# A change to a kernel

A Trainium2 kernel in raw Bass. Each change is traced through the code before it is run; then its result is given, and at the end why.

## The inputs

From the reference program:

~~~python
kernel_name = 'mk_macaron_d1_jaxref_r8_251d3d'
~~~

The reference program's inputs, by name, type and shape:

~~~text
L0_attn_x: float32 [4, 1024, 128]
L0_attn_w_attn: float32 [384, 128]
L0_attn_b_attn: float32 [384]
L0_attn_la_attn: float32 [32, 128]
L0_attn_lb_attn: float32 [384, 32]
L0_attn_w_proj: float32 [128, 128]
L0_attn_b_proj: float32 [128]
L0_attn_la_proj: float32 [32, 128]
L0_attn_lb_proj: float32 [128, 32]
L0_ffn_wg_red: float32 [16, 128]
L0_ffn_wg: float32 [8, 16]
L0_ffn_w1: float32 [8, 128, 512]
L0_ffn_b1: float32 [8, 512]
L0_ffn_w2: float32 [8, 512, 128]
L0_ffn_b2: float32 [8, 128]
~~~

## The kernel

This version passes the check below. Parts that the changes do not touch are left out, as marked.

~~~python
from contextlib import ExitStack
import concourse.bass as bass
from concourse import mybir
P = 128
ALU = mybir.AluOpType
ACT = mybir.ActivationFunctionType
F32 = mybir.dt.float32
BF16 = mybir.dt.bfloat16
I32 = mybir.dt.int32
U32 = mybir.dt.uint32
AX_X = mybir.AxisListType.X
LN_EPS = 1e-5
# ... lines 13 to 16 left out
LOWEST = -3.0e38
HEADS = 16
G4 = 4
DMA = 16
Q_PARTS = (0, 0, 0, 1, 1, 1, 2)
K_PARTS = (0, 1, 2, 0, 1, 2, 0)
STACK_RUNS = 3
def macaron_kernel(nc, x, w_attn, b_attn, la_attn, lb_attn, w_proj, b_proj, la_proj, lb_proj,
                   wg_red, wg, w1, b1, w2, b2, out):
    B, T, C = x.shape
    N = B * T
    NT = N // P
    NG = NT // G4
    E, _, F = w1.shape
    FK = F // P
    GD = wg.shape[1]
    R = la_attn.shape[0]
    NS = NT + E - 1
    HD = C // HEADS
    SCALE = float(HD) ** -0.5
    QUADS = HEADS // 4
    QT = T // P
    CW = 512
    NCH = T // CW
    DIAG = CW // P
    SR = len(Q_PARTS) * HD
# ... lines 43 to 63 stand in the diff
            return ctx.enter_context(nc.sbuf_tensor(name, shape, dt))
        def sem(name):
            return ctx.enter_context(nc.semaphore(name))
        def dram(name, shape, dt):
            return nc.dram_tensor(name, shape, dt, kind="Internal").ap()
        ps = ctx.enter_context(nc.psum_tensor("ps", [P, 8, 512], F32))
        x_sb = sb("x_sb", [P, NT, C], F32)
        z_sb = sb("z_sb", [P, NT, C], F32)
        zT = sb("zT", [P, N], F32)
        w1_sb = sb("w1_sb", [P, E, F + FK], F32)
        w2_sb = sb("w2_sb", [P, E, FK, C], F32)
        b2_rows = sb("b2_rows", [P, E * C], BF16)
        w_all = sb("w_all", [P, 4 * C], F32)
        wgate = sb("wgate", [P, E], F32)
        b_qkv = sb("b_qkv", [P, 3], F32)
        bv_all = sb("bv_all", [P, C], F32)
        bp_all = sb("bp_all", [P, C], F32)
# ... lines 81 to 87 stand in the diff
        stats = sb("stats", [P, NT, 6], F32)
        lnw = sb("lnw", [P, 6, NT], F32)
        mean = sb("mean", [P, NT], F32)
        rstd = sb("rstd", [P, NT], F32)
        logit = sb("logit", [P, NT, E], F32)
        gtmp = sb("gtmp", [P, NT, E], F32)
        slot_of = sb("slot_of", [P, NT, E], F32)
        gexp = sb("gexp", [P, NT, E], F32)
        gmax = sb("gmax", [P, 3, NT], F32)
        score = sb("score", [P, NT], F32)
        onehot = sb("onehot", [P, NT, E], BF16)
        scanA = sb("scanA", [P, NT // 2 + NT, E], F32)
        scanB = sb("scanB", [P, NT // 2 + NT, E], F32)
# ... lines 101 to 109 left out
        AW = 2 * (4 * 2 * T // 2) + 4 * QT * P + PRING * 4 * CW + 384
        arena = sb("arena", [P, AW], F32)
        def carve(at, words):
            assert at + words <= AW
            return arena[:, at:at + words], at + words
        gath, at = carve(0, NT * C)
        xin, at = carve(at, 4 * C)
        xs, at = carve(at, 2 * P)
        w1_now, at = carve(at, 2 * (F + FK))
        hT, at = carve(at, 2 * F)
        yr, at = carve(at, 4 * C)
# ... lines 121 to 126 left out
        q_stk, at = carve(0, 4 * 2 * T // 2)
        k_stk, at = carve(at, 4 * 2 * T // 2)
        v_aug, at = carve(at, 4 * QT * P)
        prob, _ = carve(at, PRING * 4 * CW)
        vf, at = carve(at, 2 * CW)
        rf, at = carve(at, 2 * CW)
        parts, at = carve(at, 2 * 3 * CW)
        q_stk = q_stk.bitcast(BF16).rearrange("p (s r t) -> p s r t", s=4, r=2)
        k_stk = k_stk.bitcast(BF16).rearrange("p (s r t) -> p s r t", s=4, r=2)
        v_aug = v_aug.rearrange("p (s j h d) -> p s j h d", s=4, j=QT, h=4)
        prob = prob.rearrange("p (s g h n) -> p s g h n", s=PRING, g=2, h=2)
        vf = vf.rearrange("p (r n) -> p r n", r=2)
        rf = rf.rearrange("p (r n) -> p r n", r=2)
        parts = parts.bitcast(BF16).rearrange("p (b r s n) -> p b r s n", b=2, r=2, s=3)
# ... lines 141 to 147 stand in the diff
        nm_parts = sb("nm_parts", [4 * QT, 3, P], BF16)
        wattn_in, at = carve(at, 3 * C)
        la_in, at = carve(at, C)
        lb_in, at = carve(at, 3 * R)
        wproj_in, at = carve(at, C)
        lap_in, at = carve(at, C)
        lbp_in, at = carve(at, R)
        lbT, at = carve(at, 4 * C)
        wattn_in = wattn_in.rearrange("p (j c) -> p j c", j=3)
        lb_in = lb_in.rearrange("p (j r) -> p j r", j=3)
        la_in, lap_in, lbT = la_in[0:R], lap_in[0:R], lbT[0:R]
        wgred_in = sb("wgred_in", [GD, C], F32)
        wg_in = sb("wg_in", [E, GD], F32)
# ... lines 161 to 165 left out
        BF_W = E * C // P
# ... lines 167 to 169 left out
        slots = dram("slots", [NS * P, C], F32)
        yslots = dram("yslots", [NS * P, C], F32)
        bias_d = dram("bias_d", [3, E * C], BF16)
        stack_d = dram("stack_d", [2, HEADS, SR, N], BF16)
        nm_d = dram("nm_d", [3, 4 * QT, P], BF16)
# ... lines 175 to 182 left out
                step(s, s % 4, s // 4)
            with eng.Fori(FIRST // 4, LAST // 4) as turn:
                for r in range(4):
                    step(turn * 4 + r, r, turn)
            for s in range(LAST, TILE_STEPS):
                step(s, s % 4, s // 4)
        def runs(s, lag):
            return not isinstance(s, int) or 0 <= s - lag < NS
        def later(s, lag):
            return not isinstance(s, int) or s - lag >= 0
        def per_ring(r):
            return (NS - r + 3) // 4
        x_in = [sem(f"x_in{g}") for g in range(4)]
# ... lines 196 to 202 stand in the diff
        bias_split = sem("bias_split")
        z_ready, zt_put, zt_got = sem("z_ready"), sem("zt_put"), sem("zt_got")
        logits_done, gate_sub, gate_exp, onehot_done, counted, pos_done = (
            sem(n) for n in ("logits_done", "gate_sub", "gate_exp", "onehot_done", "counted", "pos_done"))
        scattered = sem("scattered")
        slot_in = [sem(f"slot_in{r}") for r in range(4)]
        xt_put, xt_got, w1_got, up_done, gelu_done, down_done, y_got = (
            sem(n) for n in ("xt_put", "xt_got", "w1_got", "up_done", "gelu_done", "down_done", "y_got"))
        y_out = [sem(f"y_out{r}") for r in range(4)]
        gathered = [sem(f"gathered{g}") for g in range(4)]
        moe_added, out_done = sem("moe_added"), sem("out_done")
        SMALL_LOADS = 9
        wt_put, wt_got = sem("wt_put"), sem("wt_got")
        qk_put, v32_got, hi_got, rest_got, mid_got, parts_done = (
            sem(n) for n in ("qk_put", "v32_got", "hi_got", "rest_got", "mid_got", "parts_done"))
        qk_out = [[sem(f"q_out{b}"), sem(f"k_out{b}")] for b in range(2)]
        v_mul, v_got, k_ones, v_ones = sem("v_mul"), sem("v_got"), sem("k_ones"), sem("v_ones")
        stack_in = [sem(f"stack_in{s}") for s in range(4)]
        quad_free, vaug_in = sem("quad_free"), sem("vaug_in")
        max_mul, max_free, max_done = sem("max_mul"), sem("max_free"), sem("max_done")
        nm_pool, nm_done, nm_out, nm_in = sem("nm_pool"), sem("nm_done"), sem("nm_out"), sem("nm_in")
        score_mul = [sem("score_mulA"), sem("score_mulB")]
        exp_done = [sem("exp_doneA"), sem("exp_doneB")]
        causal_done, prob_free, sums_got, turned, rden_done = (
            sem(n) for n in ("causal_done", "prob_free", "sums_got", "turned", "rden_done"))
# ... lines 228 to 234 stand in the diff
            with eng.Fori(0, B - 1) as b:
                for r in range(QUADS):
                    quad(b, r, b * QUADS + r)
            for r in range(QUADS):
                quad(B - 1, r, (B - 1) * QUADS + r)
        BATCH_STEPS = QUADS * NSTEP
        def score_steps(eng, step, head, tail):
            def at(b, g):
                q, t = divmod(g, NSTEP)
                step(b, q, b * QUADS + q, t)
            for g in range(head):
                at(0, g)
            with eng.Fori(0, B - 1) as b:
                for g in range(head, head + BATCH_STEPS):
                    at(b, g)
            for g in range(head, BATCH_STEPS + tail):
# ... lines 251 to 270 stand in the diff
                for w in range(2):
                    eng.wait_ge(qk_out[b][w], n // 2 * OUT_RUN)
        def attention_sp(sp):
            rows = stack_d.rearrange("w h (d k) n -> w (h d) k n", d=HD)
            def store(n):
                for w in range(2):
                    sp.wait_ge(parts_done, n * 2 + (w + 1))
                    cols = slice(n * CW, (n + 1) * CW)
                    for k0, blocks, src in (((0, 3, parts[:, n % 2, w, 0:1, :].broadcast_to([P, 3, CW])),
                                             (3, 3, parts[:, n % 2, w, 1:2, :].broadcast_to([P, 3, CW])),
                                             (6, 1, parts[:, n % 2, w, 2:3, :])),
                                            ((0, 3, parts[:, n % 2, w, :, :]), (3, 3, parts[:, n % 2, w, :, :]), (6, 1, parts[:, n % 2, w, 0:1, :])))[w]:
                        sp.dma_start(rows[w, :, k0:k0 + blocks, cols], src).then_inc(qk_out[n % 2][w], DMA)
            def load_stack(b, r, u):
                sp.wait_ge(quad_free, u + 1)
                for w, stk in ((0, q_stk), (1, k_stk)):
                    for half in range(2):
                        src = stack_d[w, 4 * r + half:4 * r + half + 3:2, :, bass.ds(b * T, T)].rearrange("h s t -> s h t")
                        sp.dma_start(stk[64 * half:64 * half + SR, r, :, :], src).then_inc(stack_in[r], DMA)
            def pass_maxima(r, u):
# ... lines 291 to 295 left out
                rows = nm_d.rearrange("s (g h i) q -> h s g (i q)", g=2, h=2)
                for half in range(2):
                    sp.dma_start(q_stk[64 * half + SR:64 * half + KR, r, :, :], rows[half]).then_inc(nm_in, DMA)
            for n in range(NCH):
                store(n)
            stored(sp, NCH)
# ... lines 302 to 304 left out
            for n in range(NCH, NQK):
                store(n)
            stored(sp, NQK)
            pass_maxima(0, 0)
            def quad(b, r, u):
                if real(u + 2):
                    load_stack(b + (r + 2) // QUADS, (r + 2) % QUADS, u + 2)
                if real(u + 1):
                    pass_maxima((r + 1) % QUADS, u + 1)
            quads(sp, quad)
        def attention_pool(pool):
            pool.wait_ge(moe_added, NT)
            pool.memset(k_stk[:], 1.0).then_inc(k_ones, 1)
            pool.wait_ge(z_ready, 2 * NG)
            for g in range(NG):
                xg = x_sb[:, G4 * g:G4 * (g + 1), :]
                pool.tensor_tensor(xg, xg, bp_all[:].unsqueeze(1).broadcast_to([P, G4, C]), ALU.add).then_inc(bias_added, 1)
            pool.wait_ge(v_got, NG)
            pool.wait_ge(v_ones, 1)
            def values(b, r, u):
                pool.wait_ge(quad_free, u + 1)
                pool.sem_inc(passed_pool, 1)
                pool.tensor_copy(v_aug[:, r, :, :, 0:HD],
                                 v_all[:, bass.ds(b * QT, QT), r * 4 * HD:(r + 1) * 4 * HD].rearrange("p j (h d) -> p j h d", h=4)).then_inc(vaug_in, 1)
            values(0, 0, 0)
            def split_maxima(u):
                pool.wait_ge(max_free, turn_item(u) + 3)
                if not first(u):
                    pool.wait_ge(nm_out, u * DMA)
                pool.sem_inc(passed_pool, 1)
                pool.tensor_copy(nm_parts[:, 0, :], nm[:, 0, :]).then_inc(nm_pool, 1)
                pool.wait_ge(nm_pool, u * 3 + 1)
                pool.tensor_tensor(nm[:, 1, :], nm[:, 0, :], nm_parts[:, 0, :], ALU.subtract).then_inc(nm_pool, 1)
                pool.wait_ge(nm_pool, u * 3 + 2)
                pool.sem_inc(passed_pool, 1)
                pool.tensor_copy(nm_parts[:, 1, :], nm[:, 1, :]).then_inc(nm_pool, 1)
                pool.wait_ge(nm_pool, u * 3 + 3)
                pool.tensor_tensor(nm_parts[:, 2, :], nm[:, 1, :], nm_parts[:, 1, :], ALU.subtract).then_inc(nm_done, 1)
            split_maxima(0)
            def quad(b, r, u):
# ... lines 345 to 351 stand in the diff
                            pool.wait_ge(exp_done[g], u * NSTEP + (t + 1))
                            pool.sem_inc(passed_pool, 1)
                            tri = prob[:, t % PRING, g, :, 0:P]
                            pool.affine_select(out=tri, in_=tri, compare_op=ALU.is_ge, fill=0.0, base=0,
                                               pattern=[[0, 2], [1, P]], channel_multiplier=-1).then_inc(causal_done, 1)
            quads(pool, quad)
        def attention_act(act):
            act.wait_ge(small_in, SMALL_LOADS * DMA)
            for n in range(NQK):
                for w in range(2):
                    act.wait_ge(qk_put, n * 2 + (w + 1))
                    if n > 0:
                        act.wait_ge(rest_got, n * 2 + (w - 1))
# ... lines 365 to 372 left out
            stored(act, NQK)
            def take_sums(u, c):
                act.wait_ge(prob_free, u * NSTEP + (PRING + (DIAG, NSTEP)[c]))
                act.copy(yraw[:, c, :], ps[:, PV_BANK[c], :]).then_inc(sums_got, 1)
            def step(b, q, u, t):
                n = width(t)
                if real(u):
                    for g in range(2):
                        act.wait_ge(score_mul[g], u * NSTEP + (t + 1))
                        act.wait_ge(prob_free, u * NSTEP + (t + 1))
                        act.activation(prob[:, t % PRING, g, :, 0:n], ps[:, 2 * g:2 * g + 2, 0:n], ACT.Exp,
                                       scale=SCALE).then_inc(exp_done[g], 1)
                if t == 0 and real(u - 1):
                    take_sums(u - 1, 1)
                if t == DIAG and real(u):
# ... lines 388 to 392 left out
        def prepare_attention(v, put, own):
# ... lines 394 to 398 left out
            v.scalar_tensor_tensor(out=w_all[:], in0=ps[:, 6, :], scalar=LORA_SCALE, in1=w_all[:],
                                   op0=ALU.mult, op1=ALU.add).then_inc(wt_got, 1)
        def take_values(v, half):
            for g in range(2 * half, 2 * half + 2):
                v.wait_ge(v_mul, g + 1)
                v.tensor_tensor(v_all[:, G4 * g:G4 * (g + 1), :], ps[:, 4 + g % 2, :].rearrange("p (a c) -> p a c", a=G4),
                                bv_all[:].unsqueeze(1).broadcast_to([P, G4, C]), ALU.add).then_inc(v_got, 1)
        def attention_dve(v, moments, normalise):
            def qk_rest(n):
                for w in range(2):
                    v.wait_ge(hi_got, n * 2 + (w + 1))
                    if n > 0:
                        v.wait_ge(parts_done, n * 2 + (w - 1))
                    v.tensor_tensor(rf[:, w, :], vf[:, w, :], parts[:, n % 2, w, 0, :], ALU.subtract).then_inc(rest_got, 1)
            def qk_low(n):
# ... lines 414 to 435 stand in the diff
                v.tensor_tensor(both, both, mx0[:, :, DIAG:], ALU.max).then_inc(max_done, 1)
            def negate_maxima(u, r):
                if not first(u):
# ... lines 439 to 444 stand in the diff
                sums = ps[:, PV_BANK[c], :].rearrange("p (a h d) -> p a h d", a=DIAG, h=4)
                v.reciprocal(rden[:, c], sums[:, :, :, HD]).then_inc(rden_done, 1)
                v.wait_ge(rden_done, u * NCH + (c + 1))
                t0 = (b + (q - r) // QUADS) * QT + DIAG * c
                v.tensor_tensor(z_sb[:, bass.ds(t0, DIAG), r * 4 * HD:(r + 1) * 4 * HD].rearrange("p a (h d) -> p a h d", h=4),
                                sums[:, :, :, 0:HD], rden[:, c].unsqueeze(3).broadcast_to([P, DIAG, 4, HD]), ALU.mult).then_inc(pv_free[c], 1)
# ... lines 451 to 475 stand in the diff
                    divide(b, q, u, 0)
            score_steps(v, step, 4, 4)
            v.wait_ge(bias_added, NG)
            for g in range(NG):
                v.wait_ge(proj_mul, g + 1)
                xg = x_sb[:, G4 * g:G4 * (g + 1), :]
                v.tensor_tensor(xg, ps[:, 2 + g % 2, :].rearrange("p (a c) -> p a c", a=G4), xg, ALU.add).then_inc(proj_sum, 1)
                if g % 2:
                    v.wait_ge(proj_sum, g + 1)
                    moments(2, g // 2)
                    if g > 1:
                        normalise(2, g // 2 - 1)
        def attention_pe_weights(pe):
# ... lines 489 to 496 left out
            pe.matmul(ps[:, 6, 0:3 * C], la_in[:], lbT[:, 0:3 * C], start=True, stop=True)
            pe.matmul(ps[:, 6, 3 * C:], lap_in[:], lbT[:, 3 * C:], start=True, stop=True).then_inc(wt_put, 1)
        def attention_pe(pe):
            pe.wait_ge(wt_got, 2)
            pe.sem_inc(quad_free, 4)
            pe.sem_inc(max_free, 2)
            for c in range(NCH):
                pe.sem_inc(pv_free[c], 1)
            pe.sem_inc(prob_free, PRING)
            def value(g):
                pe.wait_ge(zt_got, NG + g + 1)
                if g >= 2:
                    pe.wait_ge(v_got, g - 1)
                for a in range(G4):
                    t = G4 * g + a
                    mm = pe.matmul(ps[:, 4 + g % 2, a * C:(a + 1) * C], zT[:, t * P:(t + 1) * P], w_all[:, 2 * C:3 * C], start=True, stop=True)
                mm.then_inc(v_mul, 1)
            for g in transposes(pe, 1):
                if g >= 2:
                    value(g - 2)
            value(NG - 2)
            value(NG - 1)
            def project(n):
                for w in range(2):
# ... lines 521 to 539 stand in the diff
                if t == 0 and g == 0:
                    pe.wait_ge(nm_in, (u + 1) * 2 * DMA)
                if not (isinstance(u, int) and u == 0 and t == 0):
                    pe.wait_ge(exp_done[g], u * NSTEP + t)
                for hh in range(2):
                    rows = slice(64 * hh, 64 * hh + KR)
                    mm = pe.matmul(ps[:, 2 * g + hh, 0:n], k_stk[rows, r, g, j * P:(j + 1) * P],
                                   q_stk[rows, r, g, (c + 1) * CW - n:(c + 1) * CW], start=True, stop=True)
                mm.then_inc(score_mul[g], 1)
            def weigh(u, r, t):
                c, j = STEPS[t]
                n = width(t)
                for g in range(2):
                    pe.wait_ge(exp_done[g], u * NSTEP + (t + 1))
                if diag(t):
                    d = sum(diag(s) for s in range(t + 1))
                    pe.wait_ge(causal_done, u * 2 * NDIAG + 2 * d)
                if t == 0:
                    pe.wait_ge(vaug_in, u + 1)
                if j == 0:
                    pe.wait_ge(pv_free[c], u + 1)
                for h in range(4):
                    mm = pe.matmul(ps[32 * h:32 * h + 32, PV_BANK[c], CW - n:CW], v_aug[:, r, j, h, :],
                                   prob[:, t % PRING, h // 2, h % 2, 0:n], start=(j == 0), stop=(j == DIAG * (c + 1) - 1))
                mm.then_inc(prob_free, 1)
            def turn_out(u, c):
                pe.wait_ge(sums_got, u * NCH + (c + 1))
                for a in range(DIAG):
                    mm = pe.transpose(ps[:, PV_BANK[c], a * P:(a + 1) * P], yraw[:, c, a * P:(a + 1) * P], ident[:])
# ... lines 569 to 575 stand in the diff
                    project(n + 1)
                if n == NCH:
# ... lines 578 to 614 stand in the diff
                    turn_out(u, 0)
            score_steps(pe, step, 2, 2)
            def proj(g):
                pe.wait_ge(yt_got, g + 1)
                if g >= 2:
                    pe.wait_ge(proj_sum, g - 1)
                for a in range(G4):
                    t = G4 * g + a
                    mm = pe.matmul(ps[:, 2 + g % 2, a * C:(a + 1) * C], zT[:, t * P:(t + 1) * P], w_all[:, 3 * C:], start=True, stop=True)
                mm.then_inc(proj_mul, 1)
            for c in range(NCH):
                pe.wait_ge(pv_free[c], NQ + 1)
            for g in range(NG):
                if g >= 2:
                    pe.wait_ge(yt_got, g - 1)
                for a in range(G4):
                    mm = pe.transpose(ps[:, g % 2, a * P:(a + 1) * P], z_sb[:, G4 * g + a, :], ident[:])
                mm.then_inc(yt_put, 1)
# ... lines 633 to 635 left out
        def transposes(pe, n):
            for g in range(NG):
# ... lines 638 to 640 left out
                for a in range(G4):
                    mm = pe.transpose(ps[:, g % 2, a * P:(a + 1) * P], z_sb[:, G4 * g + a, :], ident[:])
                mm.then_inc(zt_put, 1)
# ... lines 644 to 649 left out
        def _(sp):
# ... lines 651 to 658 left out
            sp.dma_start(slots.rearrange("(j p) c -> p j c", p=P), gath[:, 0:1, :].broadcast_to([P, NS, C])).then_inc(slots_clear, DMA)
# ... lines 660 to 665 left out
            sp.wait_ge(consts, CONSTS)
# ... lines 667 to 673 left out
            with nc.allow_non_contiguous_dma(reason="three bias values per partition"):
                sp.dma_start(b_qkv[:], b_attn.rearrange("(j p) -> p j", p=P)).then_inc(small_in, DMA)
            sp.dma_start(bv_all[:], b_attn[2 * C:].rearrange("(o c) -> o c", o=1).broadcast_to([P, C])).then_inc(small_in, DMA)
            sp.dma_start(bp_all[:], b_proj.rearrange("(o c) -> o c", o=1).broadcast_to([P, C])).then_inc(small_in, DMA)
# ... lines 678 to 686 left out
            moe(0)
            if STAGE >= 2:
                attention_sp(sp)
            if STAGE >= 3:
                moe(1)
            for g in range(4):
                if STAGE == 2:
                    sp.wait_ge(proj_sum, 2 * (g + 1))
                else:
                    sp.wait_ge(moe_added, (NT if STAGE == 3 else 0) + 8 * (g + 1))
                sp.dma_start(out_dram[:, 8 * g:8 * g + 8, :], x_sb[:, 8 * g:8 * g + 8, :]).then_inc(out_done, DMA)
            sp.wait_ge(out_done, 4 * DMA)
        @block.gpsimd
# ... lines 700 to 705 stand in the diff
            pool.memset(scanA[:], 0.0).then_inc(consts, 1)
            pool.memset(scanB[:], 0.0).then_inc(consts, 1)
            pool.memset(padA[:], 0.0).then_inc(consts, 1)
            pool.memset(padB[:], 0.0).then_inc(consts, 1)
            pool.memset(b2_rows[:].bitcast(F32), 0.0).then_inc(consts, 1)
# ... lines 711 to 722 stand in the diff
                pool.tensor_tensor(rstd[:, 8 * g:8 * g + 8], lnw[:, 5, 8 * g:8 * g + 8], minus_half[:, 0:8], ALU.pow).then_inc(root_done, 1)
            def moe(f):
                pool.wait_ge(pos_done, f + 1)
                if f == 0:
                    pool.wait_ge(slots_clear, DMA)
                for a in range(NT):
                    pool.indirect_dma_start(
                        out=slots, out_offset=bass.IndirectOffsetOnAxis(ap=pos[:, a:a + 1].bitcast(U32), axis=0),
                        in_=z_sb[:, a, :], in_offset=None, bounds_check=NS * P - 1).then_inc(scattered, DMA)
                for r in range(4):
                    pool.wait_ge(y_out[r], (f + 1) * per_ring(r) * DMA)
                for a in range(NT):
                    pool.indirect_dma_start(
# ... lines 736 to 755 left out
        def _(v):
# ... lines 757 to 762 left out
            def square_gate():
                v.wait_ge(gate_in, 2 * DMA)
                v.tensor_tensor_reduce(out=wg_sq[:], in0=wg_in[:], in1=wg_in[:], scale=1.0, scalar=0.0,
                                       op0=ALU.mult, op1=ALU.add, accum_out=wg_n[:, 0:1]).then_inc(root_in, 1)
# ... lines 767 to 785 left out
            def moments(n, g):
                G = slice(8 * g, 8 * g + 8)
# ... lines 788 to 792 left out
                put(v.tensor_tensor(lnw[:, 0, G], me, mo, ALU.add))
                put(v.tensor_tensor(lnw[:, 1, G], me, mo, ALU.subtract))
                put(v.tensor_tensor(lnw[:, 2, G], qe, qo, ALU.add))
# ... lines 796 to 798 left out
                put(v.tensor_scalar(lnw[:, 4, G], lnw[:, 2, G], 1.0 / C, LN_EPS, ALU.mult, ALU.add))
                own()
                v.scalar_tensor_tensor(out=lnw[:, 5, G], in0=lnw[:, 3, G], scalar=0.25, in1=lnw[:, 4, G],
                                       op0=ALU.mult, op1=ALU.add).then_inc(root_in, 1)
# ... lines 803 to 808 left out
            def over_e(t):
                return t.unsqueeze(2).broadcast_to([P, NT, E])
            def route(f):
# ... lines 812 to 814 left out
                put(v.tensor_reduce(gmax[:, 0, :], logit[:], AX_X, ALU.max))
# ... lines 816 to 819 left out
                put(v.tensor_tensor(logit[:], logit[:], rev[:].unsqueeze(1).broadcast_to([P, NT, E]), ALU.mult))
                own()
                put(v.tensor_reduce(gmax[:, 1, :], logit[:], AX_X, ALU.max))
# ... lines 823 to 825 left out
                put(v.tensor_reduce(gmax[:, 2, :], gexp[:], AX_X, ALU.add))
# ... lines 827 to 837 left out
                while d < NT:
                    put(v.tensor_tensor(dst[:, H:, :], src[:, H:, :], src[:, H - d:H + NT - d, :], ALU.add))
                    own()
                    src, dst, d = dst, src, 2 * d
                put(v.tensor_scalar(cnt_i[:, 0, :], src[:, H + NT - 1, :], float(P - 1), None, ALU.add))
# ... lines 843 to 850 left out
                while d < E:
                    put(v.tensor_tensor(b[:, E // 2:], a[:, E // 2:], a[:, E // 2 - d:E // 2 + E - d], ALU.add))
# ... lines 853 to 855 left out
                put(v.tensor_tensor(ebase[:], ebase[:], ends, ALU.add))
                put(v.tensor_tensor(slot_of[:], src[:, H:, :], tot, ALU.subtract))
                own()
                put(v.tensor_tensor(slot_of[:], slot_of[:], front, ALU.add))
                own()
                put(v.tensor_tensor(slot_of[:], slot_of[:], ebase[:].unsqueeze(1).broadcast_to([P, NT, E]), ALU.add))
# ... lines 862 to 864 left out
                put(v.tensor_reduce(pos_f[:], slot_of[:], AX_X, ALU.add))
                own()
                v.tensor_copy(pos[:], pos_f[:]).then_inc(pos_done, 1)
                put(v.tensor_tensor(ecmp[:], starts[:].unsqueeze(2).broadcast_to([1, NS, E - 1]),
                                    ends[0:1, 0:E - 1].unsqueeze(1).broadcast_to([1, NS, E - 1]), ALU.is_ge))
                own()
                put(v.tensor_reduce(etab_f[:], ecmp[:], AX_X, ALU.add))
                own()
                v.tensor_copy(etab[:], etab_f[:]).then_inc(etab_done, 1)
            def experts(f):
                base = f * NS
# ... lines 876 to 879 left out
                def step(s, r, turn):
                    if runs(s, 0):
                        e = v.value_load(etab[0:1, bass.ds(s, 1)], min_val=0, max_val=E - 1)
                        if later(s, 2):
                            v.wait_ge(gelu_done, s + (base - 1))
                        v.tensor_copy(w1_now[:, r % 2, :], w1_sb[:, bass.ds(e, 1), :].rearrange("p e f -> p (e f)")).then_inc(w1_got, 1)
                        v.wait_ge(xt_put, s + (base + 1))
# ... lines 887 to 890 left out
                for g in range(4):
                    v.wait_ge(gathered[g], (f + 1) * 8 * DMA)
                    for a in range(8 * g, 8 * g + 8):
                        v.scalar_tensor_tensor(out=x_sb[:, a, :], in0=gath[:, a, :], scalar=score[:, a:a + 1],
                                               in1=x_sb[:, a, :], op0=ALU.mult, op1=ALU.add).then_inc(moe_added, 1)
# ... lines 896 to 902 left out
            v.wait_ge(consts, CONSTS)
# ... lines 904 to 924 left out
        def _(act):
# ... lines 926 to 928 left out
            def experts(f):
                base = f * NS
                def step(s, r, turn):
                    if runs(s, 1):
                        act.wait_ge(up_done, s + base)
                        if later(s, 3):
                            act.wait_ge(down_done, s + (base - 2))
# ... lines 936 to 939 left out
                    if runs(s, 2):
                        act.wait_ge(down_done, s + (base - 1))
# ... lines 942 to 945 left out
                        act.copy(yr[:, q, :], ps[:, 6 + r % 2, 0:C]).then_inc(y_got, 1)
                        act.wait_ge(y_got, s + (base - 1))
# ... lines 948 to 960 left out
        def _(pe):
            def prepare():
                pe.wait_ge(consts, CONSTS)
# ... lines 964 to 971 left out
            def gate(f, n):
                def logits(g):
                    pe.wait_ge(zt_got, NG * n + g + 1)
                    for a in range(G4 * g, G4 * g + G4):
                        mm = pe.matmul(ps[:, 7, a * E:(a + 1) * E], zT[:, a * P:(a + 1) * P], wgate[:], start=True, stop=True)
                    return mm
# ... lines 978 to 986 left out
            def experts(f):
                base = f * NS
# ... lines 989 to 992 left out
                def step(s, r, turn):
                    if runs(s, 0):
                        pe.wait_ge(slot_in[r], (turn + (f * per_ring(r) + 1)) * DMA)
                        if later(s, 2):
                            pe.wait_ge(xt_got, s + (base - 1))
                        pe.transpose(ps[:, r % 2, 0:P], xin[:, r, :], ident[:]).then_inc(xt_put, 1)
                    if runs(s, 1):
                        b = 2 + (r - 1) % 2
                        pe.wait_ge(w1_got, s + base)
                        pe.wait_ge(xt_got, s + base)
                        if later(s, 3):
                            pe.wait_ge(gelu_done, s + (base - 2))
                        for k in range(FK):
                            mm = pe.matmul(ps[:, b, k * P:(k + 1) * P], w1_now[:, (r - 1) % 2, k * P:(k + 1) * P], xs[:, (r - 1) % 2, :],
                                           start=True, stop=True)
                        mm.then_inc(up_done, 1)
                    if runs(s, 2):
                        b = 6 + r % 2
                        e = pe.value_load(etab[0:1, bass.ds(s - 2, 1)], min_val=0, max_val=E - 1)
                        pe.wait_ge(gelu_done, s + (base - 1))
                        if later(s, 4):
                            pe.wait_ge(y_got, s + (base - 3))
                        for k in range(FK):
                            pe.matmul(ps[:, b, 0:C], hT[:, r % 2, k, :], w2_sb[:, bass.ds(e, 1), k, :].rearrange("p e c -> p (e c)"),
                                      start=(k == 0), stop=False)
                        pe.matmul(ps[:, b, 0:C], ones_bf[:], b2_rows[:, bass.ds(e * C, C)], start=False, stop=True).then_inc(down_done, 1)
# ... lines 1019 to 1031 left out
def kernel(**inputs):
# ... lines 1033 to 1038 left out
    for name in _INS:
        a = _np.ascontiguousarray(inputs[name])
        arrays[f"in_{name}_dram"] = a
        args.append(nc.dram_tensor(f"in_{name}_dram", a.shape, _mybir.dt.from_np(a.dtype), kind="ExternalInput").ap())
    shape = inputs["L0_attn_x"].shape
    args.append(nc.dram_tensor("out_0_dram", shape, _mybir.dt.float32, kind="ExternalOutput").ap())
# ... lines 1045 to 1047 left out
~~~

## The check

Each version is built for the chip and then run in the instruction-level simulator with its race detector on. The run must end, and the outputs must be finite and agree with the reference within bounds. A version can fail by a data race, a semaphore race, a deadlock, NaN or inf, wrong values, a read of memory that it has not written, or a refusal by the build. The simulator fills memory that was never written with NaN and refuses most reads of bytes that still belong to an earlier tile.

## Change 1, to the kernel above

~~~diff
--- before.py
+++ after.py
@@ -43,21 +43,45 @@
     KR = SR + 3
     STEPS = [(c, j) for c in range(NCH) for j in range(DIAG * (c + 1))]
     NSTEP = len(STEPS)
-    CHUNKS = [(i, kc, pr, hh) for i in range(QT) for kc in range(i // DIAG + 1) for pr in range(2) for hh in range(2)]
+    CHUNKS = []
+    for i in range(QT):
+        for kc in range(i // DIAG + 1):
+            keys = min(512, (i + 1) * P - kc * 512)
+            side = {128: 4, 256: 2}.get(keys, 1)
+            CHUNKS += [(i, kc, range(h, h + side), keys) for h in range(0, 4, side)]
     NP1 = len(CHUNKS)
-    MAX_PER = NP1 // NSTEP
-    MAX_LEAD = 6
+    TURN_AT = 2
+    MAX_START = NSTEP // 2
     MAX_ITEMS = NP1 + 1
     NQ = B * QUADS
     PRING = 3
-    assert C == P and NP1 % NSTEP == 0 and NSTEP % PRING == 0 and NT % 8 == 0
-    assert NP1 % (N // CW - NCH) == 0 and MAX_PER == 4 and MAX_LEAD % 2 == 0 and DIAG % 2 == 0
+    assert C == P and NSTEP % PRING == 0 and NT % 8 == 0
+    assert MAX_START % 2 == 0 and DIAG % 2 == 0
     def diag(t):
         c, j = STEPS[t]
         return j >= DIAG * c
     def width(t):
         c, j = STEPS[t]
         return CW - P * max(0, j - DIAG * c)
+    def max_plan():
+        work, load = [0], [0]
+        for i, kc, heads, keys in CHUNKS:
+            work.append(work[-1] + len(heads) * keys + P // 2)
+        plan = [None] * NSTEP
+        start = 0
+        for k in range(0, NSTEP, 2):
+            t = (MAX_START + k) % NSTEP
+            load.append(load[-1] + width(t) + width(t + 1))
+        for k in range(0, NSTEP, 2):
+            t = (MAX_START + k) % NSTEP
+            end = min(range(NP1 + 1), key=lambda n: abs(work[n] * load[-1] - load[k // 2 + 1] * work[-1]))
+            cut = [start + (end - start) * j // 6 for j in range(7)]
+            places = [(2 if t >= MAX_START else 1, range(cut[j], cut[j + 1])) for j in range(6)]
+            plan[t], plan[t + 1] = places[:2], places[2:]
+            start = end
+        return plan
+    MAX_PLAN = max_plan()
+    EARLY = max(r.stop for places in MAX_PLAN for ahead, r in places if ahead == 2)
     NDIAG = sum(diag(t) for t in range(NSTEP))
     with ExitStack() as ctx:
         def sb(name, shape, dt):
@@ -81,7 +105,8 @@
         ident = sb("ident", [P, P], F32)
         ones_bf = sb("ones_bf", [P, P], BF16)
         before = sb("before", [P, P], BF16)
-        causal = sb("causal", [P, 512], F32)
+        causal = sb("causal", [P, P], BF16)
+        ident_bf = sb("ident_bf", [P, P], BF16)
         rev = sb("rev", [P, E], F32)
         minus_half = sb("minus_half", [P, NT], F32)
         starts = sb("starts", [1, NS], F32)
@@ -141,7 +166,6 @@
         v_all = sb("v_all", [P, NT, C], F32)
         yraw = sb("yraw", [P, NCH, CW], F32)
         rden = sb("rden", [P, NCH, DIAG, 4], F32)
-        junk = sb("junk", [P, 2, 512], BF16)
         mx = sb("mx", [P, 2, 4, QT], F32)
         mx0 = sb("mx0", [P, 4, QT], F32)
         nm = sb("nm", [4 * QT, 3, P], F32)
@@ -196,7 +220,7 @@
         w1_in, w2_in, small_in, gate_in, bias_i, bias_out, bias_back = (
             sem(n) for n in ("w1_in", "w2_in", "small_in", "gate_in", "bias_i", "bias_out", "bias_back"))
         consts, zeros_done, slots_clear = sem("consts"), sem("zeros_done"), sem("slots_clear")
-        CONSTS = 15
+        CONSTS = 17
         bn_done, etab_done, root_in, root_done = sem("bn_done"), sem("etab_done"), sem("root_in"), sem("root_done")
         dve = sem("dve")
         wprep_pe, wprep_got = sem("wprep_pe"), sem("wprep_got")
@@ -228,7 +252,7 @@
         pv_free = [sem(f"pv_free{c}") for c in range(NCH)]
         y_ready, yt_put, yt_got, proj_mul, proj_sum, bias_added = (
             sem(n) for n in ("y_ready", "yt_put", "yt_got", "proj_mul", "proj_sum", "bias_added"))
-        passed, passed_pool = sem("passed"), sem("passed_pool")
+        passed_pool = sem("passed_pool")
         OUT_RUN = STACK_RUNS * DMA
         NQK = N // CW
         def quads(eng, quad):
@@ -251,20 +275,16 @@
                 at(B - 1, g)
         def real(u):
             return not isinstance(u, int) or 0 <= u < NQ
-        def max_chunks(t):
-            n = MAX_PER * (t + MAX_LEAD)
-            ahead, n = (1, n) if n < NP1 else (2, n - NP1)
-            return ahead, range(n, n + MAX_PER)
         def first(u):
             return isinstance(u, int) and u == 0
         def chunk_item(u, n):
-            return n if first(u) else u * MAX_ITEMS + (n - 1 + (n >= MAX_PER))
+            return n if first(u) else u * MAX_ITEMS + (n - 1 + (n >= TURN_AT))
         def turn_item(u):
-            return (u + 1) * MAX_ITEMS + (MAX_PER - 1 if real(u + 1) else -1)
+            return (u + 1) * MAX_ITEMS + (TURN_AT - 1 if real(u + 1) else -1)
         def chunk_bank(u, r, n):
-            return 5 + (n if first(u) else r * MAX_ITEMS + n - 1 + (n >= MAX_PER)) % 2
+            return 5 + (n if first(u) else r * MAX_ITEMS + n - 1 + (n >= TURN_AT)) % 2
         def turn_bank(u, r):
-            return 5 + ((r + 1) * MAX_ITEMS + (MAX_PER if real(u + 1) else 0) - 1) % 2
+            return 5 + ((r + 1) * MAX_ITEMS + (TURN_AT if real(u + 1) else 0) - 1) % 2
         PV_BANK = (4, 7)
         def stored(eng, n):
             for b in range(2):
@@ -345,7 +365,7 @@
                 if real(u + 1):
                     values(b + (r + 1) // QUADS, (r + 1) % QUADS, u + 1)
                 for t in range(NSTEP):
-                    if t == NSTEP - MAX_LEAD and real(u + 1):
+                    if t == MAX_START and real(u + 1):
                         split_maxima(u + 1)
                     if diag(t):
                         for g in range(2):
@@ -414,22 +434,6 @@
                 for w in range(2):
                     v.wait_ge(mid_got, n * 2 + (w + 1))
                     v.tensor_tensor(parts[:, n % 2, w, 2, :], rf[:, w, :], parts[:, n % 2, w, 1, :], ALU.subtract).then_inc(parts_done, 1)
-            def maxima(u, r, chunks):
-                for n in chunks:
-                    i, kc, pr, hh = CHUNKS[n]
-                    keys = min(512, (i + 1) * P - kc * 512)
-                    item = chunk_item(u, n)
-                    v.wait_ge(max_mul, item + 1)
-                    bank = ps[:, chunk_bank(u, r, n), 0:keys]
-                    h = 2 * pr + hh
-                    if kc == i // DIAG:
-                        v.wait_ge(max_free, item + 1)
-                        v.sem_inc(passed, 1)
-                        v.tensor_tensor_reduce(out=junk[:, n % 2, 0:keys], in0=bank, in1=causal[:, 512 - keys:512], scale=1.0,
-                                               scalar=LOWEST, op0=ALU.add, op1=ALU.max,
-                                               accum_out=mx[:, r % 2, h, i:i + 1]).then_inc(max_free, 1)
-                    else:
-                        v.tensor_reduce(mx0[:, h, i:i + 1], bank, AX_X, ALU.max).then_inc(max_free, 1)
             def join_maxima(u, r):
                 v.wait_ge(max_free, chunk_item(u, NP1 - 1) + 3)
                 both = mx[:, r % 2, :, DIAG:]
@@ -439,6 +443,16 @@
                     v.wait_ge(nm_done, u)
                 v.wait_ge(max_mul, turn_item(u) + 1)
                 v.tensor_scalar(nm[:, 0, :], ps[0:4 * QT, turn_bank(u, r), 0:P], -1.0, None, ALU.mult).then_inc(max_free, 1)
+            def maxima(u, r, chunks):
+                for n in chunks:
+                    if n == TURN_AT and not first(u):
+                        negate_maxima(u - 1, r - 1)
+                    i, kc, heads, keys = CHUNKS[n]
+                    item = chunk_item(u, n)
+                    v.wait_ge(max_mul, item + 1)
+                    bank = ps[:, chunk_bank(u, r, n), 0:len(heads) * keys].rearrange("p (h k) -> p h k", k=keys)
+                    to = mx[:, r % 2, :, :] if kc == i // DIAG else mx0[:]
+                    v.tensor_reduce(to[:, heads.start:heads.stop, i], bank, AX_X, ALU.max).then_inc(max_free, 1)
             def divide(b, q, u, c):
                 r = q % QUADS
                 v.wait_ge(turned, u * NCH + (c + 1))
@@ -451,25 +465,23 @@
             for n in range(NCH):
                 qk_rest(n)
                 qk_low(n)
-            per = NP1 // (NQK - NCH)
+            share = [k * NP1 // (NQK - NCH) for k in range(NQK - NCH + 1)]
             for n in range(NCH, NQK):
                 qk_rest(n)
-                at = (n - NCH) * per
-                maxima(0, 0, range(at, at + per // 2))
+                chunks = range(share[n - NCH], share[n - NCH + 1])
+                maxima(0, 0, chunks[:len(chunks) // 2])
                 qk_low(n)
-                maxima(0, 0, range(at + per // 2, at + per))
+                maxima(0, 0, chunks[len(chunks) // 2:])
             join_maxima(0, 0)
-            maxima(1, 1, range(MAX_PER))
-            negate_maxima(0, 0)
-            maxima(1, 1, range(MAX_PER, MAX_PER * MAX_LEAD))
+            maxima(1, 1, range(EARLY))
             def step(b, q, u, t):
-                ahead, chunks = max_chunks(t)
-                if real(u + ahead):
-                    maxima(u + ahead, (q + ahead) % QUADS, chunks)
-                if t == NSTEP - MAX_LEAD - 1 and real(u + 1):
-                    join_maxima(u + 1, (q + 1) % QUADS)
-                if t == NSTEP - MAX_LEAD and real(u + 1):
-                    negate_maxima(u + 1, (q + 1) % QUADS)
+                if t == MAX_START and real(u + 1) and not real(u + 2):
+                    negate_maxima(u + 1, q + 1)
+                for ahead, chunks in MAX_PLAN[t]:
+                    if real(u + ahead):
+                        maxima(u + ahead, q + ahead, chunks)
+                        if NP1 - 1 in chunks:
+                            join_maxima(u + ahead, q + ahead)
                 if t == 2 and real(u - 1):
                     divide(b, q - 1, u - 1, 1)
                 if t == DIAG + 2 and real(u):
@@ -521,19 +533,29 @@
                     if n > 0:
                         pe.wait_ge(v32_got, n * 2 + (w - 1))
                     pe.matmul(ps[:, 2 + w, :], w_all[:, w * C:(w + 1) * C], zT[:, n * CW:(n + 1) * CW], start=True, stop=True).then_inc(qk_put, 1)
-            def max_scores(u, r, chunks):
-                for n in chunks:
-                    i, kc, pr, hh = CHUNKS[n]
-                    keys = min(512, (i + 1) * P - kc * 512)
-                    rows = slice(64 * hh, 64 * hh + SR)
-                    pe.wait_ge(max_free, chunk_item(u, n) + 1)
-                    pe.matmul(ps[:, chunk_bank(u, r, n), 0:keys], q_stk[rows, r, pr, i * P:(i + 1) * P],
-                              k_stk[rows, r, pr, kc * 512:kc * 512 + keys], start=True, stop=True).then_inc(max_mul, 1)
             def turn_maxima(u, r):
                 pe.wait_ge(max_done, u + 1)
                 pe.wait_ge(max_free, turn_item(u) + 1)
                 pe.transpose(ps[0:4 * QT, turn_bank(u, r), 0:P], mx[:, r % 2, :, :].rearrange("p h i -> p (h i)"),
                              ident[:]).then_inc(max_mul, 1)
+            def max_scores(u, r, chunks):
+                for n in chunks:
+                    if n == TURN_AT and not first(u):
+                        turn_maxima(u - 1, r - 1)
+                    i, kc, heads, keys = CHUNKS[n]
+                    bank = chunk_bank(u, r, n)
+                    diagonal = kc == i // DIAG
+                    pe.wait_ge(max_free, chunk_item(u, n) + 1)
+                    for at, h in enumerate(heads):
+                        pr, hh = divmod(h, 2)
+                        rows = slice(64 * hh, 64 * hh + SR)
+                        mm = pe.matmul(ps[:, bank, at * keys:(at + 1) * keys], q_stk[rows, r % QUADS, pr, i * P:(i + 1) * P],
+                                       k_stk[rows, r % QUADS, pr, kc * 512:kc * 512 + keys], start=True, stop=not diagonal)
+                    if diagonal:
+                        tri = ps[:, bank, 0:len(heads) * keys].rearrange("p (h k) -> p h k", k=keys)[:, :, keys - P:keys]
+                        mm = pe.matmul(tri, ident_bf[:], causal[:].unsqueeze(1).broadcast_to([P, len(heads), P]),
+                                       start=False, stop=True)
+                    mm.then_inc(max_mul, 1)
             def scores(u, r, t, g):
                 c, j = STEPS[t]
                 n = width(t)
@@ -569,7 +591,7 @@
                     if c == NCH - 1 and a == 0:
                         mm.then_inc(quad_free, 1)
                 mm.then_inc(turned, 1)
-            per = NP1 // (NQK - NCH)
+            share = [k * NP1 // (NQK - NCH) for k in range(NQK - NCH + 1)]
             project(0)
             for n in range(NQK):
                 if n + 1 < NQK:
@@ -578,37 +600,32 @@
                     pe.wait_ge(v_got, NG)
                     pe.wait_ge(stack_in[0], 4 * DMA)
                 if n >= NCH:
-                    max_scores(0, 0, range((n - NCH) * per, (n - NCH + 1) * per))
+                    max_scores(0, 0, range(share[n - NCH], share[n - NCH + 1]))
             pe.wait_ge(v32_got, 2 * NQK)
             pe.wait_ge(stack_in[1], 4 * DMA)
-            max_scores(1, 1, range(MAX_PER))
-            turn_maxima(0, 0)
-            max_scores(1, 1, range(MAX_PER, MAX_PER * MAX_LEAD))
+            max_scores(1, 1, range(EARLY))
             for g in range(2):
                 scores(0, 0, 0, g)
             def step(b, q, u, t):
                 nq, nt = divmod(q * NSTEP + t + 1, NSTEP)
                 nu = u + (nq - q)
-                if t == NSTEP - MAX_LEAD and real(u + 2):
+                if t == MAX_START and real(u + 2):
                     pe.wait_ge(stack_in[(q + 2) % QUADS], (b + ((q + 2) // QUADS + 1)) * 4 * DMA)
-                def some_max(at, part):
-                    ahead, chunks = max_chunks(at)
+                def some_max(place):
+                    ahead, chunks = MAX_PLAN[t][place]
                     if real(u + ahead):
-                        max_scores(u + ahead, (q + ahead) % QUADS, chunks[part])
-                odd = t % 2
+                        max_scores(u + ahead, q + ahead, chunks)
+                if t == MAX_START and real(u + 1) and not real(u + 2):
+                    turn_maxima(u + 1, q + 1)
                 for g in range(2):
                     if real(nu):
                         scores(nu, nq % QUADS, nt, g)
-                    some_max(t - odd, slice(g + 2 * odd, g + 2 * odd + 1))
-                if odd:
-                    if real(u):
-                        weigh(u, q % QUADS, t - 1)
-                    if t - 1 == NSTEP - MAX_LEAD and real(u + 1):
-                        turn_maxima(u + 1, (q + 1) % QUADS)
-                    some_max(t, slice(0, 2))
-                    if real(u):
-                        weigh(u, q % QUADS, t)
-                    some_max(t, slice(2, 4))
+                    some_max(g)
+                if t % 2:
+                    for late in (1, 0):
+                        if real(u):
+                            weigh(u, q % QUADS, t - late)
+                        some_max(3 - late)
                 if t == 1 and real(u - 1):
                     turn_out(u - 1, 1)
                 if t == DIAG + 1 and real(u):
@@ -700,6 +717,7 @@
         def _(pool):
             pool.memset(gath[:, 0, :], 0.0).then_inc(zeros_done, 1)
             pool.memset(ident[:], 0.0).then_inc(consts, 1)
+            pool.memset(ident_bf[:], 0.0).then_inc(consts, 1)
             pool.memset(ones_bf[:], 1.0).then_inc(consts, 1)
             pool.memset(before[:], 1.0).then_inc(consts, 1)
             pool.memset(causal[:], 0.0).then_inc(consts, 1)
@@ -711,12 +729,14 @@
             pool.memset(minus_half[:], -0.5).then_inc(consts, 1)
             pool.iota(rev[:], [[-1, E]], base=E, channel_multiplier=0, allow_small_or_imprecise_dtypes=True).then_inc(consts, 1)
             pool.iota(starts[:], [[P, NS]], base=0, channel_multiplier=0, allow_small_or_imprecise_dtypes=True).then_inc(consts, 1)
-            pool.wait_ge(consts, CONSTS - 3)
+            pool.wait_ge(consts, CONSTS - 4)
             pool.affine_select(out=ident[:], in_=ident[:], compare_op=ALU.not_equal, fill=1.0, base=0,
                                pattern=[[-1, P]], channel_multiplier=1).then_inc(consts, 1)
             pool.affine_select(out=before[:], in_=before[:], compare_op=ALU.is_gt, fill=0.0, base=0,
                                pattern=[[1, P]], channel_multiplier=-1).then_inc(consts, 1)
-            pool.affine_select(out=causal[:, 384:512], in_=causal[:, 384:512], compare_op=ALU.is_ge, fill=LOWEST, base=0,
+            pool.affine_select(out=ident_bf[:], in_=ident_bf[:], compare_op=ALU.not_equal, fill=1.0, base=0,
+                               pattern=[[-1, P]], channel_multiplier=1).then_inc(consts, 1)
+            pool.affine_select(out=causal[:], in_=causal[:], compare_op=ALU.is_ge, fill=LOWEST, base=0,
                                pattern=[[-1, P]], channel_multiplier=1).then_inc(consts, 1)
             def deviation(n, g):
                 pool.wait_ge(root_in, 4 * n + g + 2)
~~~

### Trace

1. The hunks in order, without judgement.
- `CHUNKS` now groups heads. `TURN_AT`, `MAX_START`, `max_plan`, `MAX_PLAN` and `EARLY` are new.
- `causal` becomes [P,P] bf16, `ident_bf` is new and `junk` goes. `CONSTS` is 17 and semaphore `passed` goes.
- The item and bank formulas for banks 5/6 use `TURN_AT`. Pool splits at `MAX_START`.
- DVE `maxima` becomes a grouped `tensor_reduce` into `mx`/`mx0`, with the negate placed inside it. The prologue uses `share`, and `step` uses the plan.
- PE `max_scores` writes several heads per bank plus a mask matmul, with the turn placed inside it.
- Pool builds `ident_bf` and the smaller `causal`.

2. Sizes. `PV_BANK` has two entries and the groups of eight run four times, so NCH=2, T=1024, QT=8, NT=32, NSTEP=12, NQK=8, NQ=16. Chunks per i: 1, 2, 4, 4, 4+1, 4+2, 4+4, 4+4, total NP1=38 and `MAX_ITEMS`=39. The largest group is 4*128, 2*256 or 1*512 words, which is 2 KiB, exactly one bank.

3. Does the plan cover 0..37 once, in order? Chunk works are 576, except 448 for chunks 3-6 and 26-29, total 20864. Pair loads from t=6 are 1024, 896, 384, 896, 384, 1024, total 4608. The ends come out 9, 16, 19, 26, 30, 38. Pair (6,7) cuts 0,1,3,4,6,7,9; pair (10,11) cuts 16,16,17,17,18,18,19; pair (4,5) cuts 30,31,32,34,35,36,38. Even steps hold two places and odd steps four. PE uses `some_max(g)` for 0 and 1, then `3 - late` gives 2 and 3. `EARLY` is 19, and step 0 of unit 0 resumes unit 1 at 19. Coverage is exact on both engines.

4. Item numbers. Unit 0 takes 0..37. Unit 1 has n=0 at 38, n=1 at 39, `turn_item(0)`=39+1=40, n=2 at 41 and n=37 at 76. Unit 2 starts at 77. Unit 15 ends at 15*39+37=622 and its turn is 16*39-1=623. At u=14, t=6, the explicit turn and negate run on both engines, since unit 16 is not real. No number is skipped or reused.

5. Banks. Does the unreduced `q + ahead` upset parity? q reaches 4 in the loop, and 4*39 is even, so parity still follows the item: item 38 is bank 5, turn 40 is bank 5, item 41 is bank 6, last turn (4*39-1)%2=1 is bank 6. `r % QUADS` guards the stack index and `r % 2` guards `mx`. PE waits `max_free >= item + 1`. With the initial 2, the value after item k is k+3, so item-2 has been evacuated. Only one engine is in a bank at a time.

6. `mx` and `mx0` reuse. `join_maxima` waits for `chunk_item(u, 37) + 3`, so every reduce has landed. Chunks 0 and 1 of unit u+1 write the other `mx` half. `mx0` is first rewritten by chunk 11, whose `max_mul` follows the turn, and the turn waited on `max_done`. Unit u+2 chunk 0 writes the `mx` half that the turn of u read, and its `max_mul` is later than that turn. Ordered.

7. Can the moved turn deadlock? The join for unit u+1 is on DVE at t=5, with chunk 37. PE reaches the turn at t=6, between chunks 1 and 2, and DVE negates at the same place. Pool splits at t=6, before its diagonal step 8. PE needs `nm_in` only at t=11. DVE's `divide(u,0)` at t=6 comes after the negate and needs `turned` from PE step 5. The `nm_done` wait is on the previous split. In the prologue, `share` is 0,6,12,19,25,31,38, the same list on both engines, and `scores(0,0,0,g)` follows the turn of unit 0. No cycle appears.

8. Constants. Earlier, 12 increments preceded the selects and three followed. Now 13 precede (`CONSTS - 4`=13) and four follow, giving 17. `pe.wait_ge(consts, CONSTS)` in `prepare` covers `ident_bf` and `causal`. -3.0e38 is finite in bf16. The select keeps 0 where p-k>=0, which is key at or before query. Identity products are zero or one times a finite number, so no NaN arises.

9. Operands. `tri` is [P,h,128] inside one bank, and the moving operand is a stride-0 broadcast of bf16, at most 512 columns. The reduce reads [P,h,k] from PSUM and writes fp32 [P,h] to SBUF. The removed `passed` increments sat only in the removed function, as far as printed.

10. Does the mask really accumulate? For `side` 4, four matmuls run with `start=True`, then the mask with `start=False`. The Trainium skill (PSUM page) states that `first_mm` clears the written-bits of the whole 2 KiB bank on the quadrants written, leaving the data. So head 3's start clears the bits of heads 0..2. The mask then overwrites their diagonal columns and adds only for head 3. For `side` 2, the first head of each pair loses its last 128 columns in the same way. Chunks 0, 1, 2, 15, 20 and 21 are affected. Single-head chunks accumulate correctly.

11. What does the lost score do? Every row of an overwritten block holds 0 at permitted keys and about -3e38 elsewhere. The maximum becomes 0 (i=0), or the larger of 0 and the surviving columns. It is finite and never unwritten. This number goes only to `nm`, whose three parts are added to all scores of a query in rows SR..KR. The Exp output feeds both the weighted values and the sum column HD, and `divide` takes their quotient. A common shift cancels, so any moderate offset gives the same attention.

12. When would it not cancel? Only if scaled scores approach the fp32 exponent limit, near 88: overflow from a max that is too low, or an empty sum from one that is too high. Scores are products over HD=8 of projections of layer-normed rows, scaled by 8^-0.5. The input weight scale is not printed, so neither event is shown. The causal mask on the actual probabilities is applied separately by Pool's `affine_select` on `prob`, untouched by this fault.

13. Weighing. Items, banks, waits and constants agree. The riskiest access is the `start=False` mask over several started regions in one bank: it spoils some maxima, yet the normalisation `sums[..., 0:HD] * rden` removes the shift. The remaining risks are large scores, or a simulator objection to a start inside an open group, on which the Trainium skill says that the chip raises no error. A pass is the likelier forecast.

Verdict before the run: it passes the check (chance of passing: 69 in 100).

### Result

The version failed with a data race.

~~~text
PsumBankConflict: PSUM bank conflict (core 0): PE WRITE(ps) and the earlier PE WRITE(ps) both use PSUM bank 5, partitions 0-31, and nothing orders them: the earlier instruction is PE instruction #542 and engine PE is only synchronized with PE instructions through #539. PSUM collision: two Tensor Engine matmuls from different row tiles (stationary operands at SBUF partitions 0 and 64, tiling mode 64x128) write the same PSUM bank quadrant (partitions 0-127 and 0-127) without ordering. The PE array runs different row tiles of one tiling mode concurrently; on trn2 this is NRT error 1004 (PSUM_COLLISION) at 4 or more fp32 columns per matmul and silently wrong sums at 1-2 columns.
Prior Instruction I-6564 :  PE Matmult wait:S[max_free]>=1 out=[dt.float32@ps_set+2560:[[4096, 128], [1, 128]]] in=[dt.bfloat16@arena_set+8192:[[37632, 56], [1, 128]], dt.bfloat16@arena_set:[[37632, 56], [1, 128]]] start_tensor_calc=True stop_tensor_calc=False tile_size=(64, 128) tile_position=(0, 0) 
Current Instruction I-6565 :  PE Matmult out=[dt.float32@ps_set+2688:[[4096, 128], [1, 128]]] in=[dt.bfloat16@arena_set+2416640:[[37632, 56], [1, 128]], dt.bfloat16@arena_set+2408448:[[37632, 56], [1, 128]]] start_tensor_calc=True stop_tensor_calc=False tile_size=(64, 128) tile_position=(64, 0) 
~~~

## Trying a fix

Both writes are the PE's own. The earlier matmul fills columns 0-127 of bank 5 (2560 = 5 * 512) from row tile 0; the current one starts at 2688 from row tile 64. They are heads 0 and 1 of chunk 0. `side` 4 or 2 groups adjacent heads, and `rows = slice(64 * hh, 64 * hh + SR)` puts odd heads at partition 64. Only the group's first matmul follows a wait, so the two row tiles meet in one bank. A repair must keep each bank to one row tile: pairing heads 0, 2 and 1, 3 does so without a stall. The reduce then needs a step of two. The second `start=True` also clears the written-bits on which the mask relies, as step 10 found, so only the first head may start.

~~~diff
--- before.py
+++ after.py
@@ -48,6 +48,6 @@
         for kc in range(i // DIAG + 1):
             keys = min(512, (i + 1) * P - kc * 512)
-            side = {128: 4, 256: 2}.get(keys, 1)
-            CHUNKS += [(i, kc, range(h, h + side), keys) for h in range(0, 4, side)]
+            groups = [range(h, h + 3, 2) for h in range(2)] if keys <= 256 else [range(h, h + 1) for h in range(4)]
+            CHUNKS += [(i, kc, heads, keys) for heads in groups]
     NP1 = len(CHUNKS)
     TURN_AT = 2
@@ -453,5 +453,5 @@
                     bank = ps[:, chunk_bank(u, r, n), 0:len(heads) * keys].rearrange("p (h k) -> p h k", k=keys)
                     to = mx[:, r % 2, :, :] if kc == i // DIAG else mx0[:]
-                    v.tensor_reduce(to[:, heads.start:heads.stop, i], bank, AX_X, ALU.max).then_inc(max_free, 1)
+                    v.tensor_reduce(to[:, heads.start:heads.stop:heads.step, i], bank, AX_X, ALU.max).then_inc(max_free, 1)
             def divide(b, q, u, c):
                 r = q % QUADS
@@ -551,5 +551,5 @@
                         rows = slice(64 * hh, 64 * hh + SR)
                         mm = pe.matmul(ps[:, bank, at * keys:(at + 1) * keys], q_stk[rows, r % QUADS, pr, i * P:(i + 1) * P],
-                                       k_stk[rows, r % QUADS, pr, kc * 512:kc * 512 + keys], start=True, stop=not diagonal)
+                                       k_stk[rows, r % QUADS, pr, kc * 512:kc * 512 + keys], start=(at == 0), stop=not diagonal)
                     if diagonal:
                         tri = ps[:, bank, 0:len(heads) * keys].rearrange("p (h k) -> p h k", k=keys)[:, :, keys - P:keys]
~~~

Every group now stays in one row tile, and the wait on `max_free` separates groups that reuse a bank. `NP1` becomes 40 and `MAX_ITEMS` 41; four units still shift the bank by an even count. The plan ends at 10, 18, 21, 28, 32 and 40, so the turn stays in step 6 and the join in step 5. The remaining risk is the mask matmul, which uses all 128 rows behind a 64-row tile with no wait. Chance of passing: 80 in 100.

The patched version passed the check.

The run confirms that one row tile per bank, with a single `start=True` per group, passes; the patched version was not run on a chip. The patch cures the race but gives up the four-head groups, at two more chunks. "A repair must keep each bank to one row tile" is too strong: a PE wait in `max_scores` for the completion of the earlier row tile's matmul would also order them. "Only the first head may start" holds only while one mask follows all heads. The `start` hunk was not tested alone.

## Why change 1 failed

The rule is in the message and on the Trainium skill's PSUM page: different row tiles may not write one bank together, and software must keep them apart. Queue order on the PE does not do that. A chip would be harmed: the page gives error 1004 at 4 or more fp32 columns per matmul, and these have 128. Before the change each chunk held one head, and a bank was reused only after a `max_free` wait.

The trace in hindsight. Step 5 went wrong. It closed with "Only one engine is in a bank at a time", assuming that matmuls of one engine cannot collide. Printing `rows` for h = 0 and h = 1 beside the one `bank` would have shown the two row tiles. Step 9 checked the columns but not the row tile. Step 13 repeated the error with "Items, banks, waits and constants agree", and named as remaining risks only large scores and an objection to a start inside an open group.

Step 10's second fault is sound by the PSUM page. The patched version does not have it, because only the first head of a group starts: the next head finds its bits clear and overwrites, and the mask then adds to both. Whether that fault alone would have failed the check was not run; steps 11 and 12 argue that the shift cancels at moderate scores.

The counts in steps 2 to 4 and the `share` list hold on recount for the failing version.

To carry over. When a change packs several matmuls with fewer than 128 contraction rows into one PSUM bank, list each one's start partition and tiling mode beside its bank, and look for an ordering wait or an explicit drain wherever the row tiles differ within one tiling mode and one bank quadrant. If a later matmul accumulates there, also check which `start=True` last cleared the bank's bits.
